# A change to a kernel

A Trainium2 kernel in raw Bass. Each change is traced through the code before it is run; then its result is given, and at the end why.

## The inputs

From the reference program:

~~~python
kernel_name = 'mk_xattn_ffn_d2_seqx_r4_1ad2f1'
~~~

The reference program's inputs, by name, type and shape:

~~~text
x: float32 [32, 256, 256]
ctx_768: float32 [32, 77, 192]
L0_xattn_Wq: float32 [256, 1024]
L0_xattn_Wk: float32 [192, 1024]
L0_xattn_Wv: float32 [192, 1024]
L0_xattn_Wo: float32 [1024, 256]
L0_xattn_bo: float32 [256]
L0_ffn_w_gate: int32 [768, 256]
L0_ffn_w_up: int32 [768, 256]
L0_ffn_w_down: int32 [256, 768]
L1_xattn_Wq: float32 [256, 1024]
L1_xattn_Wk: float32 [192, 1024]
L1_xattn_Wv: float32 [192, 1024]
L1_xattn_Wo: float32 [1024, 256]
L1_xattn_bo: float32 [256]
L1_ffn_rhs: float32 [256, 256]
~~~

## The kernel

This version passes the check below. Parts that the changes do not touch are left out, as marked.

~~~python
from contextlib import ExitStack
import numpy as np
import concourse.bass as bass
from concourse import mybir
ALU = mybir.AluOpType
ACT = mybir.ActivationFunctionType
F32 = mybir.dt.float32
F32R = mybir.dt.float32r
F16 = mybir.dt.float16
I32 = mybir.dt.int32
AX_X = mybir.AxisListType.X
P = 128
# ... lines 13 to 17 left out
INT8_MAX = 127.0
MAGIC = 1.5 * 2.0 ** 23
def xattn_ffn_kernel(nc, x, ctx, wq0, wk0, wv0, wo0, bo0, w_gate, w_up, w_down,
                     wq1, wk1, wv1, wo1, bo1, rhs, out):
    B, NQ, D = x.shape
# ... lines 23 to 25 left out
    QT = NQ // P
    KT = D // P
    MT = INNER // P
    HC = HID // P
# ... lines 30 to 35 left out
    NG = TOK // GRP
# ... lines 37 to 40 left out
    NB = 2 * B
# ... lines 42 to 48 left out
    with stack:
        def sb(name, shape, dt, where=stack):
            return where.enter_context(nc.sbuf_tensor(name, shape, dt))
        def sem(name):
            return stack.enter_context(nc.semaphore(name))
# ... lines 54 to 72 left out
        x_in, xn = (x_pair[:, i, :].rearrange("p (t d) -> p t d", d=D) for i in range(2))
        st1 = sb("st1", [P, QT, 6], F32)
        mv1 = sb("mv1", [P, QT, 2], F32)
        ve1 = sb("ve1", [P, QT], F32)
        rs1 = sb("rs1", [P, QT], F32)
# ... lines 78 to 84 left out
        nmr = [sb(f"nmr{i}", [P, QT], F32) for i in (1, 2, 3)]
# ... lines 86 to 134 left out
        s_x = sem("s_x")
        s_st, s_mv, s_ve, s_rs, s_xn = (sem(f"s_{a}") for a in ("st", "mv", "ve", "rs", "xn"))
# ... lines 137 to 169 left out
        s_kvf = sem("s_kvf")
# ... lines 171 to 174 left out
        KVT = 2 * KVL
        RING = 4
        assert KVT % RING == 0
        LATE_AT = ((0, 0), (0, 1), (0, 2), (0, 3), (1, 1), (1, 3), (2, 0), (2, 1))
        LATE = len(LATE_AT)
        LATE_BASE = NG * KVT - LATE
# ... lines 181 to 192 left out
        def kv_bank(j, kind, a):
            if kind == "k":
                return psum[:, 2 + j % RING, 0:HG]
            return psum[0:SUBV[a][1], 2 + j % RING, 0:512]
# ... lines 197 to 203 left out
        def after(eng, s, count):
            if not (isinstance(count, int) and count <= 0):
                eng.wait_ge(s, count)
# ... lines 207 to 209 left out
        s_xt, s_xh, s_xl = sem("s_xt"), sem("s_xh"), sem("s_xl")
        s_x16h, s_x16l, s_xd = sem("s_x16h"), sem("s_x16l"), sem("s_xd")
        s_q, s_qh, s_ql = sem("s_q"), sem("s_qh"), sem("s_ql")
        s_var = [sem(f"s_var{i}") for i in range(3)]
        s_inv = [sem(f"s_inv{i}") for i in range(3)]
        s_nmr = [sem(f"s_nmr{i}") for i in range(3)]
        s_stgo = [sem(f"s_stgo{i}") for i in range(3)]
        STORE_LATE = {(0, 3): 1, (1, 1): 2, (2, 1): 3, (2, 3): 4}
        x_src = [x.rearrange("b (t p) d -> b p t d", p=P), mid_d.rearrange("b (t p) d -> b p t d", p=P)]
        def home(b):
# ... lines 220 to 229 left out
        def turn_rows(sp, b, like):
            sp.wait_ge(s_x16l, b)
# ... lines 232 to 261 left out
        def normalise(act, dst, src, rs, k, s_done):
            for t in range(QT):
                act.activation(dst[:, t, :], src[:, t, :], ACT.Identity, scale=rs[:, t:t + 1],
                               bias=nmr[k][:, t:t + 1]).then_inc(s_done, 1)
        def cast_rows(act, b):
            act.wait_ge(s_xn, QT * (b + 1))
            after(act, s_xd, 16 * (b - 1))
            high(act, x16[:, :, 0, :], xn).then_inc(s_x16h, 1)
        def low(dve, dst, src, hi):
            return dve.tensor_tensor(dst, src, hi, ALU.subtract)
        def low_q(dve, i, src):
            return dve.scalar_tensor_tensor(out=qT_l[i][:, :, :], in0=src, scalar=Q_DOWN, in1=qT_h[i][:, :, :],
                                            op0=ALU.mult, op1=ALU.subtract)
        def normalise_rows(dve, k, dst, src, mv, rs, count, s_done):
            dve.wait_ge(s_inv[k], count)
            dve.sem_inc(s_stgo[k], 1)
            for t in range(QT):
                dve.tensor_scalar(dst[:, t, :], src[:, t, :], mv[:, t, 0:1], rs[:, t:t + 1], ALU.subtract,
                                  ALU.mult).then_inc(s_done, 1)
        def spreads(dve, src, st, s_done):
            for t in range(QT):
                dve.bn_stats(st[:, t, :], src[:, t, :]).then_inc(s_done, 1)
        def moments(dve, k, st, mv, ve, s_spread, s_done, b):
            dve.wait_ge(s_spread, QT * (b + 1))
            dve.sem_inc(s_stgo[k], 1)
            for t in range(QT):
# ... lines 288 to 303 stand in the diff
        WEIGHT_AT = {5: 2, 9: 3, 17: 4, 20: 5}
        INTS_FROM = (KVL + 18, KVL + 23, KVT + 18, KVT + 23, KVT + 43, KVT + 48)
        WEIGHTS_AFTER = {(1, 0, 2): 0, (1, 0, 3): 1, (1, 1, 4): 2, (2, 0, 0): 3, (2, 0, 3): 5}
        SPLIT_AT = {(0, 20): 0, (0, 23): 1, (1, 29): 0, (1, 33): 1, (2, 29): 0, (2, 33): 1}
        with nc.Block() as block:
            @block.sync
            def _(sp):
# ... lines 311 to 348 left out
                def store_keys(i, l, half):
                    sp.wait_ge(s_kvf, RING + i * KVT + l * KVL + (half + 1) * MT)
# ... lines 351 to 354 left out
                def store_values(i, l, t):
                    t0, rows = SUBV[t]
                    sp.wait_ge(s_kvf, RING + i * KVT + l * KVL + 2 * MT + (t + 1) * HALVES)
# ... lines 358 to 377 left out
                def load_rows(b):
                    sp.dma_start(x_in, batch_of(x_src[0], b)).then_inc(s_x, 16)
# ... lines 380 to 386 left out
                sp.wait_ge(s_xn, QT)
# ... lines 388 to 395 left out
                sp.wait_ge(s_xn, QT * 2)
# ... lines 397 to 402 left out
            def _(pool):
# ... lines 404 to 413 left out
                for done, j in ((0, 6), (3, 7)):
                    _, hi, lo, rows = kv_items[j]
                    pool.wait_ge(s_k[j], 16 * len(kv_items[j][0]))
                    pool.tensor_scalar(kv_raw[j], kv_raw[j], W_UP, None, ALU.mult).then_inc(s_kp, 1)
# ... lines 418 to 439 left out
                def paced(j):
                    pool.wait_ge(s_kvf, RING + j)
# ... lines 442 to 455 left out
                pool.wait_ge(s_mv, QT)
                pool.tensor_tensor(ve1[:, :], mv1[:, :, 1], eps[:, :], ALU.add).then_inc(s_ve, 1)
# ... lines 458 to 463 stand in the diff
                    act.wait_ge(s_k[j], 16 * len(kv_items[j][0]))
                    act.activation(kv_items[j][1], kv_raw[j], ACT.Copy, scale=W_UP).then_inc(s_kh, 1)
# ... lines 466 to 495 left out
                for i in range(NG):
                    for j, tile in enumerate(in_first_part(i)):
# ... lines 498 to 513 left out
                        if (i, j) == (NG - 1, 35):
                            act.wait_ge(s_nmr[0], 1)
# ... lines 516 to 518 left out
            def _(dve):
                def kv_low(j):
                    _, hi, lo, rows = kv_items[j]
                    dve.wait_ge(s_kh, j + 1)
                    dve.scalar_tensor_tensor(out=lo, in0=kv_raw[j][0:rows, :], scalar=W_UP, in1=hi[0:rows, :],
                                             op0=ALU.mult, op1=ALU.subtract).then_inc(s_kl, 1)
# ... lines 525 to 532 left out
                def split_group(g, part):
                    dve.wait_ge(s_cgh, 2 * (g - 1) + part + 1)
                    if part == 0:
                        low(dve, cx16[:, 1, :, :], cg[:, :, 0:P], cx16[:, 0, :, :]).then_inc(s_cgl, 1)
                    else:
                        low(dve, cx16[:, 2, :, DCR:P], cg[:, :, P:DC], cx16[:, 2, :, 0:DCR]).then_inc(s_cgl, 1)
                def low_tile(i, j, l, kind, a, b):
                    dve.wait_ge(s_kvh, i * KVT + j + 1)
                    dve.scalar_tensor_tensor(out=kv_place(1, kind, a, b), in0=kv_source(j, kind, a), scalar=O_DOWN,
                                             in1=kv_place(0, kind, a, b), op0=ALU.mult,
                                             op1=ALU.subtract).then_inc(s_kvf, 1)
# ... lines 544 to 561 left out
                def qo_low(k):
                    _, hi, lo, scale = qo_items[k]
                    dve.wait_ge(s_wh, k + 1)
                    dve.scalar_tensor_tensor(out=lo, in0=qo_raw[k], scalar=scale,
                                             in1=hi, op0=ALU.mult, op1=ALU.subtract).then_inc(s_wl, 1)
                def scales_of_rhs():
                    dve.wait_ge(s_rt, 1)
                    rt = psum[:, 0, :].rearrange("p (t d) -> p t d", d=D)
                    dve.tensor_reduce(r_amax[:, :], rt, AX_X, ALU.max, apply_absolute_value=True).then_inc(s_rq, 1)
                    dve.wait_ge(s_rq, 1)
                    dve.tensor_scalar(r_scale[:, :], r_amax[:, :], 1e-12, 1.0 / INT8_MAX, ALU.max,
                                      ALU.mult).then_inc(s_rq, 1)
# ... lines 574 to 580 left out
                def round_rhs():
                    dve.wait_ge(s_rq, 5)
                    dve.tensor_scalar(r_q2, r_q, -INT8_MAX, MAGIC, ALU.max, ALU.add).then_inc(s_rq, 1)
                    dve.wait_ge(s_rq, 6)
                    dve.tensor_scalar(r_q, r_q2, MAGIC, None, ALU.subtract).then_inc(s_rq, 1)
                def spread_scale(t):
# ... lines 587 to 590 left out
                    dve.tensor_scalar(r_sp, ident[:, :], 0.0, r_scale[:, t:t + 1], ALU.mult, ALU.add).then_inc(s_rq, 1)
# ... lines 592 to 594 left out
                for i in range(NG):
                    for j, tile in enumerate(in_first_part(i)):
# ... lines 597 to 619 left out
                        if (i, j) == (3, 16):
                            dve.wait_ge(s_x, 16)
                            spreads(dve, x_in, st1, s_st)
                            dve.wait_ge(s_st, QT)
                            for t in range(QT):
                                dve.bn_aggr(mv1[:, t, :], st1[:, t, :]).then_inc(s_mv, 1)
                        if (i, j) == (3, 18):
                            dve.wait_ge(s_rs, 1)
                            for t in range(QT):
                                dve.tensor_scalar(xn[:, t, :], x_in[:, t, :], mv1[:, t, 0:1], rs1[:, t:t + 1],
                                                  ALU.subtract, ALU.mult).then_inc(s_xn, 1)
                        if (i, j) == (3, 22):
                            dve.wait_ge(s_xh, 1)
                            low(dve, turned_rows(0, 1), FIRST.rearrange("p k (t q) -> p t k q", q=P),
                                turned_rows(0, 0)).then_inc(s_xl, 1)
                        if (i, j) == (3, 28):
                            dve.wait_ge(s_qh, 1)
                            low_q(dve, 0, RG[0]).then_inc(s_ql, 1)
                        if (i, j) == (3, 30):
# ... lines 639 to 646 stand in the diff
            def _(pe):
                def turn_half(n):
# ... lines 649 to 672 left out
                def tile_product(i, j, l, kind, a, b):
# ... lines 674 to 683 left out
                    pe.wait_ge(s_kvf, i * KVT + j + 1)
# ... lines 685 to 718 left out
                pe.sem_inc(s_kvf, RING)
                pe.wait_ge(s_z, 6)
                turn_half(0)
                for i in range(NG):
                    for j, tile in enumerate(in_first_part(i)):
# ... lines 724 to 736 left out
                        if (i, j) == (3, 20):
                            pe.wait_ge(s_rq, 11)
                            pe.wait_ge(s_xn, QT)
                            turn(pe, FIRST, xn).then_inc(s_xt, 1)
# ... lines 741 to 756 left out
        x1 = sb("x1", [P, QT, D], F32)
        st2, st3 = (sb(f"st{i}", [P, QT, 6], F32) for i in (2, 3))
        mv2, mv3 = (sb(f"mv{i}", [P, QT, 2], F32) for i in (2, 3))
        rs2, rs3 = (sb(f"rs{i}", [P, QT], F32) for i in (2, 3))
        ve2, ve3 = (sb(f"ve{i}", [P, QT], F32) for i in (2, 3))
        yn = sb("yn", [P, QT, D], F32)
        x2 = sb("x2", [P, QT, D], F32)
        x216 = sb("x216", [P, QT, 2, D], F16)
        x2T = sb("x2T", [P, QT, 2, KT, P], F16)
        th = sb("th", [P, 2, NQ], F32)
        sg = sb("sg", [P, 2, NQ], F32)
# ... lines 768 to 774 stand in the diff
        q_a = sb("q_a", [P, QT, D], F32)
        q_i = sb("q_i", [P, QT, D], F16)
# ... lines 777 to 789 left out
        s_st2, s_mv2, s_x2 = sem("s_st2"), sem("s_mv2"), sem("s_x2")
        s_st3, s_mv3, s_yn = sem("s_st3"), sem("s_mv3"), sem("s_yn")
        s_x216h, s_x216l, s_x2d = sem("s_x216h"), sem("s_x216l"), sem("s_x2d")
        s_g, s_th, s_sg, s_hf, s_hh = sem("s_g"), sem("s_th"), sem("s_sg"), sem("s_hf"), sem("s_hh")
        s_hlp, s_hld = sem("s_hlp"), sem("s_hld")
        s_d, s_yx, s_yd = sem("s_d"), sem("s_yx"), sem("s_yd")
        s_y, s_ys = sem("s_y"), sem("s_ys")
        s_am, s_ls, s_li, s_qa, s_qi = sem("s_am"), sem("s_ls"), sem("s_li"), sem("s_qa"), sem("s_qi")
        s_qt, s_qe, s_a1, s_ya, s_ysum, s_yo = (sem(f"s_{a}") for a in ("qt", "qe", "a1", "ya", "ysum", "yo"))
        mid_rows = mid_d.rearrange("b (t p) d -> b p t d", p=P)
        out_rows = out.rearrange("b (t p) d -> b p t d", p=P)
# ... lines 801 to 811 left out
        def weighed(like, u):
            return OV_END if (like, u) == (NB, UNITS - 1) else OV
        FAR = range(-3, 4)
        def layers(h):
            return {d: (h + d) // B if 0 <= h + d < NB else None for d in FAR}
        LOW_DVE = (1, 4)
        LOW_POOL = tuple(c for c in range(HC) if c not in LOW_DVE)
        def uses(lay):
            out = []
            for u in range(UNITS):
                if lay[(u + 2) // UNITS] is not None:
                    out.append(("q", u))
                if u == 0 and lay[-3] == 0:
                    out += [("gu", 4), ("gu", 5)]
# ... lines 826 to 836 stand in the diff
                        out.append(("gu", 1))
                    if lay[-2] == 1:
                        out.append(("turned_q", 0))
                if u == 3 and lay[-2] == 1:
                    out += [("quant", 0), ("quant", 1)]
                if u == 3 and lay[-2] == 0:
                    out += [("gu", 2), ("gu", 3)]
            return out
        def released(use, h):
# ... lines 846 to 852 left out
            if kind == "gu":
                return s_hf, HC * (h - 2 if k < 4 else h - 3) + k + 1
            if kind == "down":
# ... lines 856 to 887 left out
        with nc.Block() as block:
            @block.sync
            def _(sp):
# ... lines 891 to 894 left out
                def store_late_values(t):
                    t0, rows = SUBV[t]
                    sp.wait_ge(s_kvf, RING + LATE_BASE + (t - LATE_T + 1) * HALVES)
# ... lines 898 to 907 left out
                def turn_second_rows(b):
                    sp.wait_ge(s_x216l, b + 1)
                    after(sp, s_g, HC * b)
                    sp.dma_start_transpose(x2T[:, :, :, :, :].rearrange("p t r k q -> p (t r k) q"),
                                           x216[:, :, :, :].rearrange("p t r d -> p (t r d)")).then_inc(s_x2d, 16)
                def store_output(b):
                    sp.wait_ge(s_ysum, b + 1)
                    sp.dma_start(batch_of(out_rows, b), yo[:, :, :]).then_inc(s_yo, 16)
# ... lines 916 to 922 left out
                def body(h, like, lay, plan):
# ... lines 924 to 937 left out
                    for u in range(UNITS):
                        turning = lay[(u - 1) // UNITS] is not None
                        if u == 0 and lay[-1] is not None:
# ... lines 941 to 944 left out
                        if u == 0 and lay[0] is not None and like > 0:
                            sp.wait_ge(s_s, QT * n)
                            load_keys(sp, 1, h - lay[0] * B, lay[0])
                        if u == 2 and lay[1] is not None:
                            sp.wait_ge(s_s, QT * (n + 2))
# ... lines 950 to 957 stand in the diff
                            turn_rows(sp, h + 1, like + 1)
                        if u == 1 and lay[0] is not None:
                            after(sp, s_pv, n - 2)
                            load_values(0, at_own, lay[0])
                        if u == 3 and lay[0] is not None:
                            after(sp, s_pv, n)
                            load_values(1, at_own, lay[0])
                        if u == 3 and lay[-3] == 0:
                            sp.wait_ge(s_yn, QT * (h - 2))
# ... lines 967 to 972 stand in the diff
                            after(sp, s_xt, h + 3 - B)
                            sp.dma_start(xn, batch_of(n_rows, b_far)).then_inc(s_nl, 16)
                        if u == 3 and lay[3] == 0:
                            sp.wait_ge(s_xn, QT * (h + 3))
                            sp.dma_start(x_in[:, :, :], batch_of(x_src[0], b_first)).then_inc(s_x, 16)
# ... lines 978 to 984 left out
                for h in range(NB + 2):
# ... lines 986 to 991 left out
            def _(pe):
# ... lines 993 to 1024 left out
                def weigh_values(k, u, v_need, p_need, o):
# ... lines 1026 to 1028 left out
                    else:
                        pe.wait_ge(s_e, QT * UNITS * NB)
# ... lines 1031 to 1041 left out
                def gate_up(c, o):
                    for a, w in ((0, wgT), (1, wuT)):
                        oo = o[:, a, :].rearrange("p (t q) -> p t q", q=P)
                        terms = [(k, part) for k in range(KT) for part in range(2)]
                        for q, (k, part) in enumerate(terms):
                            last = product(pe, oo, w[:, k, c * P:(c + 1) * P], x2T[:, :, part, k, :], True,
                                           start=(q == 0), stop=(q == len(terms) - 1))
                    last.then_inc(s_g, 1)
                def down(t, o):
                    terms = [(c, hh) for c in range(HC) for hh in (hT_h, hT_l)]
                    for q, (c, hh) in enumerate(terms):
                        last = product(pe, o[:, 0, :], hh[:, c, t * P:(t + 1) * P], wdT[:, c, :], True, start=(q == 0),
                                       stop=(q == len(terms) - 1))
                    last.then_inc(s_d, 1)
# ... lines 1056 to 1060 left out
                def late_values(e):
                    if e >= 2:
                        pe.wait_ge(s_kvf, RING + LATE_BASE + e - 1)
# ... lines 1064 to 1071 left out
                def body(h, like, lay, plan):
                    n = UNITS * h
                    def bank(*use):
                        where, before = plan[use]
                        if before is not None:
                            pe.wait_ge(*released(before[0], h + before[1]))
                        return RG[where]
                    for u in range(UNITS):
                        three, four = lay[(u - 3) // UNITS], lay[-1]
                        if u == 0 and lay[-3] == 0:
# ... lines 1082 to 1091 stand in the diff
                            if u == 2 and lay[1] == 0:
                                pe.wait_ge(s_xd, 16 * (h + 1))
                            if u == 2 and lay[1] == 1:
                                pe.wait_ge(s_xl, h + 3 - B)
                            queries(pe, (u + 2) % UNITS, lay[(u + 2) // UNITS], like + (u + 2) // UNITS, bank("q", u), True)
                        if u == 3 and lay[-2] == 1:
# ... lines 1098 to 1114 stand in the diff
                            weigh_values(n + u - 3, (u - 3) % UNITS, 16 * (h + (u - 3) // UNITS + 1),
                                         32 * (h + (u - 3) // UNITS + 1), OV_END)
                        if four is not None:
# ... lines 1118 to 1123 stand in the diff
                        if three is not None and (like, u) != (NB, 2):
                            weigh_values(n + u - 3, (u - 3) % UNITS, 16 * (h + (u - 3) // UNITS + 1),
# ... lines 1126 to 1136 stand in the diff
            @block.scalar
            def _(act):
                def body(h, like, lay, plan):
                    n = UNITS * h
                    def bank(*use):
                        return RG[plan[use][0]]
                    def tanh_gate(c, b):
                        k = HC * b + c
                        act.wait_ge(s_g, k + 1)
                        after(act, s_sg, k - 1)
                        act.activation(th[:, c % 2, :], bank("gu", c)[:, 0, :], ACT.Tanh,
                                       scale=G_SCALE).then_inc(s_th, 1)
# ... lines 1149 to 1153 left out
                    def high_probabilities(v, t):
                        k = UNITS * (NB - 1) + v
                        act.wait_ge(s_p, QT * k + t + 1)
                        act.wait_ge(s_pt[(v - 2) % UNITS], 32 * (NB - 1 + v // 2))
# ... lines 1158 to 1165 left out
                    for u in range(UNITS):
                        if u == 0 and lay[-3] == 0:
# ... lines 1168 to 1175 stand in the diff
                            high_hidden(1, h - 2)
                        if lay[-1] is not None:
                            act.wait_ge(s_pv, n + u - 3)
                            high(act, oT_h[u % 2][:, :, :], weighed(like, u)).then_inc(s_oh, 1)
                        if (like, u) == (NB, 0):
                            high_probabilities(2, 1)
                            high_probabilities(3, 0)
                        if (like, u) == (NB, 1):
                            high_probabilities(3, 1)
                        if late_tile(like, u) is not None:
# ... lines 1186 to 1188 left out
                            act.wait_ge(s_kv, LATE_BASE + e + 1)
                            high(act, late_place(0, e), late_bank(e), O_DOWN).then_inc(s_kvh, 1)
                        if u == 2 and lay[-2] == 1 and like <= NB:
                            act.wait_ge(s_li, h - 1 - B)
                            after(act, s_qi, h - 2 - B)
                            for t in range(QT):
                                act.activation(q_a[:, t, :], x2[:, t, :], ACT.Copy, scale=linv[:, t:t + 1],
                                               bias=MAGIC).then_inc(s_qa, 1)
                        if u == 0 and lay[-3] == 0:
                            tanh_gate(4, h - 3)
                        if u == 1 and lay[-3] == 0:
                            high_hidden(4, h - 3)
                        if lay[(u + 1) // UNITS] is not None:
# ... lines 1202 to 1204 left out
                        if u == 1 and lay[-3] == 0:
                            tanh_gate(5, h - 3)
                        if lay[0] is not None:
                            exponentials(n + u, u % 2, 0)
                        if u == 1 and lay[1] == 1:
# ... lines 1210 to 1219 stand in the diff
                            act.wait_ge(s_nmr[2], h - 2)
                            act.wait_ge(s_ys, 16 * (h - 2))
                            normalise(act, yn, y, rs3, 2, s_yn)
                        if u == 3 and lay[-2] == 0:
# ... lines 1224 to 1229 stand in the diff
                            act.wait_ge(s_x2, QT * (h - 1))
                            after(act, s_x2d, 16 * (h - 2))
                            high(act, x216[:, :, 0, :], x2[:, :, :]).then_inc(s_x216h, 1)
                        if u == 2 and lay[-2] == 0:
                            tanh_gate(1, h - 2)
# ... lines 1235 to 1238 left out
            def _(dve):
                def body(h, like, lay, plan):
                    n = UNITS * h
                    def bank(*use):
                        return RG[plan[use][0]]
                    def sigmoid_gate(c, b):
                        dve.wait_ge(s_th, HC * b + c + 1)
                        dve.scalar_tensor_tensor(out=sg[:, c % 2, :], in0=th[:, c % 2, :], scalar=1.0,
                                                 in1=bank("gu", c)[:, 0, :], op0=ALU.add,
                                                 op1=ALU.mult).then_inc(s_sg, 1)
                    def hidden(c, b):
                        o = bank("gu", c)
                        dve.wait_ge(s_sg, HC * b + c + 1)
                        if c == 1:
                            after(dve, s_hlp, len(LOW_POOL) * b)
                        elif c >= 2 and c - 2 in LOW_POOL:
                            dve.wait_ge(s_hlp, len(LOW_POOL) * b + LOW_POOL.index(c - 2) + 1)
                        dve.scalar_tensor_tensor(out=hf[:, c % 2, :], in0=o[:, 1, :], scalar=HID_SCALE,
                                                 in1=sg[:, c % 2, :], op0=ALU.mult, op1=ALU.mult).then_inc(s_hf, 1)
                    def low_hidden(c, b):
                        dve.wait_ge(s_hh, HC * b + c + 1)
                        low(dve, hT_l[:, c, :], hf[:, c % 2, :], hT_h[:, c, :]).then_inc(s_hld, 1)
                    def out_rows(t):
                        dve.wait_ge(s_d, QT * (h - 3) + t + 1)
                        dve.wait_ge(s_yx, h - 2)
                        dve.scalar_tensor_tensor(out=y[:, t, :], in0=bank("down", t)[:, 0, :], scalar=FFN_SCALE,
# ... lines 1265 to 1271 stand in the diff
                    def maxima(k, i, t):
                        dve.wait_ge(s_s, QT * k + t + 1)
                        dve.tensor_reduce(nmax[i][:, t, :], SC[:, t, :].rearrange("p (h k) -> p h k", k=NK), AX_X,
                                          ALU.max, negate=True).then_inc(s_m, 1)
                    def reciprocals(k, i, t):
                        dve.wait_ge(s_e, QT * k + t + 1)
                        dve.reciprocal(rden[i][:, t, :], den[i][:, t, :]).then_inc(s_r, 1)
                    for u in range(UNITS):
# ... lines 1280 to 1292 stand in the diff
                            low_rows(dve, h + 2)
                        if lay[(u - 1) // UNITS] is not None:
                            reciprocals(n + u - 1, (u - 1) % 2, 1)
                        if lay[0] is not None:
# ... lines 1297 to 1308 stand in the diff
                        if u == 2 and lay[-2] == 1:
                            dve.wait_ge(s_qa, QT * (h - 1 - B))
                            after(dve, s_qt, h - 2 - B)
                            dve.tensor_scalar(q_i[:, :, :], q_a[:, :, :], MAGIC + INT8_MAX, MAGIC,
                                              ALU.min, ALU.subtract).then_inc(s_qi, 1)
                        if lay[0] is not None:
                            maxima(n + u, u % 2, 1)
                        if u == 0 and lay[-2] == 1:
                            dve.wait_ge(s_x1, h - 1)
                            spreads(dve, x1, st2, s_st2)
                            moments(dve, 1, st2, mv2, ve2, s_st2, s_mv2, h - 2)
                        if u == 0 and like == NB + 1:
                            for t in range(QT):
# ... lines 1322 to 1332 stand in the diff
                            dve.wait_ge(s_end, 2)
                            for t in range(QT):
                                dve.tensor_scalar(q_a[:, t, :], x2[:, t, :], step_n[:, t:t + 1], MAGIC, ALU.mult,
                                                  ALU.add).then_inc(s_qa, 1)
                        if late_tile(like, u) is not None:
                            e = late_tile(like, u)
                            dve.wait_ge(s_kvh, LATE_BASE + e + 1)
# ... lines 1340 to 1380 stand in the diff
                            dve.tensor_tensor(x_res[:, :, :], x_res[:, :, :], bias, ALU.add).then_inc(s_xb, 1)
                        if u == 2 and lay[-2] == 1:
                            dve.wait_ge(s_qt, h - 1 - B)
                            after(dve, s_a1, QT * (h - 2 - B))
                            dve.tensor_scalar(qiT[:, :, :], as_f16(bank("turned_q", 0)), -INT8_MAX, None,
                                              ALU.max).then_inc(s_qe, 1)
                        if u == 2 and lay[-3] == 0:
                            out_rows(1)
                        if u == 0 and lay[-3] == 0:
                            hidden(4, h - 3)
                        if u == 3 and lay[-2] == 0:
                            sigmoid_gate(2, h - 2)
# ... lines 1393 to 1403 stand in the diff
                            dve.tensor_tensor(yo[:, :, :], ya[:, :, :], x1[:, :, :], ALU.add).then_inc(s_ysum, 1)
                        if u == 2 and lay[-3] == 0:
                            dve.wait_ge(s_yd, QT * (h - 2))
                            spreads(dve, y, st3, s_st3)
                        if u == 2 and lay[-2] == 0:
                            sigmoid_gate(1, h - 2)
                        if u == 2 and lay[-2] == 0:
                            hidden(1, h - 2)
                        if u == 3 and lay[-1] is not None:
                            dve.wait_ge(s_oa, h)
                            dve.wait_ge(s_xb, h)
                            after(dve, s_x2, QT * (h - 1))
# ... lines 1416 to 1419 left out
                            dve.scalar_tensor_tensor(out=x1[:, :, :], in0=OA, scalar=O_DOWN, in1=x_res[:, :, :],
                                                     op0=ALU.mult, op1=ALU.add).then_inc(s_x1, 1)
                bodies(dve, body, (1, 2))
            @block.gpsimd
            def _(pool):
                def body(h, like, lay, plan):
                    def low_hidden(c, b):
                        pool.wait_ge(s_hh, HC * b + c + 1)
                        pool.tensor_tensor(hT_l[:, c, :], hf[:, c % 2, :], hT_h[:, c, :],
                                           ALU.subtract).then_inc(s_hlp, 1)
                    def weights_of(b, v, t):
# ... lines 1431 to 1435 left out
                        pool.tensor_tensor(pr[:, t, :, :], ex[i][:, t, :, :], r, ALU.mult).then_inc(s_p, 1)
# ... lines 1437 to 1450 left out
                    for u in range(UNITS):
                        if u == 0 and lay[-3] == 0:
                            low_hidden(2, h - 3)
# ... lines 1454 to 1457 left out
                        if (like, u) == (NB - 1, 3):
                            weights_of(h, 2, 1)
                        elif (like, u) == (NB, 0):
# ... lines 1461 to 1463 left out
                        elif lay[(u - 1) // UNITS] is not None:
                            probabilities(h + (u - 1) // UNITS, (u - 1) % UNITS, 1,
                                          (5, h - 3) if u == 1 and lay[-3] == 0 else None)
                        elif u == 1 and lay[-3] == 0:
                            low_hidden(5, h - 3)
                        if u == 0 and lay[-3] == 0:
                            low_hidden(3, h - 3)
                        if u == 3 and lay[-2] == 0:
                            after(pool, s_y, 16 * (h - 1))
# ... lines 1473 to 1487 stand in the diff
                            inverse(pool, 1, ve2, rs2, h)
                for h in range(NB + 2):
# ... lines 1490 to 1494 left out
def kernel(**inputs):
# ... lines 1496 to 1501 left out
    for name in _INS:
        a = _np.ascontiguousarray(inputs[name])
        arrays[f"in_{name}_dram"] = a
        args.append(nc.dram_tensor(f"in_{name}_dram", a.shape, _mybir.dt.from_np(a.dtype), kind="ExternalInput").ap())
    for i, (shape, dtype) in enumerate(_OUTS):
        dt = _mybir.dt.from_np(_np.dtype(dtype))
        args.append(nc.dram_tensor(f"out_{i}_dram", shape, dt, kind="ExternalOutput").ap())
# ... lines 1509 to 1511 left out
~~~

## The check

Each version is built for the chip and then run in the instruction-level simulator with its race detector on. The run must end, and the outputs must be finite and agree with the reference within bounds. A version can fail by a data race, a semaphore race, a deadlock, NaN or inf, wrong values, a read of memory that it has not written, or a refusal by the build. The simulator fills memory that was never written with NaN and refuses most reads of bytes that still belong to an earlier tile.

## Change 1, to the kernel above

~~~diff
--- before.py
+++ after.py
@@ -288,16 +288,16 @@
                 dve.bn_aggr(mv[:, t, :], st[:, t, :]).then_inc(s_done, 1)
             dve.wait_ge(s_done, QT * (b + 1))
             dve.tensor_scalar(ve[:, :], mv[:, :, 1], EPS, None, ALU.add).then_inc(s_var[k], 1)
-        def shift(dve, k, mv, rs, count):
-            dve.wait_ge(s_inv[k], count)
-            dve.scalar_tensor_tensor(out=nmr[k][:, :], in0=mv[:, :, 0], scalar=-1.0, in1=rs[:, :],
-                                     op0=ALU.mult, op1=ALU.mult).then_inc(s_nmr[k], 1)
         def low_rows(dve, b):
             dve.wait_ge(s_x16h, b)
             low(dve, x16[:, :, 1, :], xn, x16[:, :, 0, :]).then_inc(s_x16l, 1)
         def inverse(pool, k, ve, rs, count):
             pool.wait_ge(s_var[k], count)
             pool.tensor_tensor(rs[:, :], ve[:, :], half_neg[:, :], ALU.pow).then_inc(s_inv[k], 1)
+        def shift(pool, k, mv, rs, count):
+            pool.wait_ge(s_inv[k], count)
+            pool.scalar_tensor_tensor(out=nmr[k][:, :], in0=mv[:, :, 0], scalar=-1.0, in1=rs[:, :],
+                                      op0=ALU.mult, op1=ALU.mult).then_inc(s_nmr[k], 1)
         CONVERT_AT = {(1, 16): 0, (1, 20): 1, (1, 42): 2, (1, 46): 3, (2, 16): 4, (2, 20): 5}
         QO_AT = {(0, 43): 0, (0, 47): 1, (1, 6): 2, (1, 24): 3, (1, 50): 4, (2, 6): 5, (2, 24): 6, (3, 41): 7}
         QO_LOW_AT = {(i, j + 1): k for (i, j), k in QO_AT.items()}
@@ -458,6 +458,7 @@
                 pool.wait_ge(s_ve, 1)
                 pool.tensor_tensor(rs1[:, :], ve1[:, :], half_neg[:, :], ALU.pow).then_inc(s_rs, 1)
                 inverse(pool, 0, ve1, rs1, 1)
+                shift(pool, 0, mv1, rs1, 1)
             @block.scalar
             def _(act):
                 def kv_high(j):
@@ -639,8 +640,6 @@
                             dve.wait_ge(s_x, 32)
                             spreads(dve, x_in, st1, s_st)
                             moments(dve, 0, st1, mv1, ve1, s_st, s_mv, 1)
-                        if (i, j) == (3, 33):
-                            shift(dve, 0, mv1, rs1, 1)
                         if (i, j) == (3, 37):
                             low_rows(dve, 1)
             @block.tensor
@@ -768,7 +767,7 @@
         hf = sb("hf", [P, 2, NQ], F32)
         hT_h = sb("hT_h", [P, HC, NQ], F16)
         hT_l = sb("hT_l", [P, HC, NQ], F16)
-        am = sb("am", [P, QT], F32)
+        am = sb("am", [P, QT, 2], F32)
         am_n, step_n = sb("am_n", [P, QT], F32), sb("step_n", [P, QT], F32)
         lsc = sb("lsc", [P, QT], F32)
         linv = sb("linv", [P, QT], F32)
@@ -826,11 +825,11 @@
                 if u == 1:
                     if lay[1] == 1:
                         out.append(("turned_x", 0))
-                    if lay[-2] == 0:
-                        out.append(("gu", 0))
                 if u == 2:
                     if lay[-3] == 0:
                         out.append(("down", 0))
+                    if lay[-2] == 0:
+                        out.append(("gu", 0))
                     if lay[-3] == 0:
                         out.append(("down", 1))
                     if lay[-2] == 0:
@@ -950,8 +949,6 @@
                             load_keys(sp, 0, h + 1 - lay[1] * B, lay[1])
                         if turning:
                             turn_probabilities(n + u - 1, (u - 1) % UNITS, 0)
-                        if u == 0 and lay[-2] == 0:
-                            turn_second_rows(h - 2)
                         if u == 0 and lay[-3] == 1:
                             store_output(h - 3 - B)
                         if u == 0 and lay[1] == 0 and like >= 4:
@@ -967,6 +964,8 @@
                             sp.dma_start(batch_of(n_rows, b_mid), yn[:, :, :]).then_inc(s_ys, 16)
                         if turning:
                             turn_probabilities(n + u - 1, (u - 1) % UNITS, 1)
+                        if u == 1 and lay[-2] == 0:
+                            turn_second_rows(h - 2)
                         if u == 2 and lay[2] == 1:
                             sp.wait_ge(s_ys, 16 * (h + 4 - B))
                             after(sp, s_x16l, B - 1 if h + 2 == B else 0)
@@ -1082,10 +1081,6 @@
                             gate_up(4, bank("gu", 4))
                         if lay[0] is not None:
                             scores(n + u, u, 32 * (h + 1))
-                        if u == 2 and lay[-3] == 0:
-                            pe.wait_ge(s_hlp, len(LOW_POOL) * (h - 2))
-                            pe.wait_ge(s_hld, len(LOW_DVE) * (h - 2))
-                            down(0, bank("down", 0))
                         if u == 3 and lay[-2] == 0:
                             gate_up(2, bank("gu", 2))
                         if ("q", u) in plan:
@@ -1098,17 +1093,20 @@
                             pe.wait_ge(s_qe, h - 1 - B)
                             for t in range(QT):
                                 quantised(t, bank("quant", t))
+                        if u == 2 and lay[-3] == 0:
+                            pe.wait_ge(s_hlp, len(LOW_POOL) * (h - 2))
+                            pe.wait_ge(s_hld, len(LOW_DVE) * (h - 2))
+                            down(0, bank("down", 0))
+                        if u == 2 and lay[-2] == 0:
+                            pe.wait_ge(s_x2d, 16 * (h - 1))
+                            if like == 2:
+                                pe.wait_ge(s_kvf, RING + LATE_BASE + LATE - 1)
+                            gate_up(0, bank("gu", 0))
                         if u == 0 and lay[-3] == 0:
                             gate_up(5, bank("gu", 5))
                         if u == 1 and lay[1] == 1:
                             pe.wait_ge(s_nl, 16 * (h + 2 - B))
                             turn(pe, bank("turned_x", 0), xn).then_inc(s_xt, 1)
-                        if u == 2 and lay[-3] == 0:
-                            down(1, bank("down", 1))
-                        if u == 2 and lay[-2] == 0:
-                            if like == 2:
-                                pe.wait_ge(s_kvf, RING + LATE_BASE + LATE)
-                            gate_up(1, bank("gu", 1))
                         if u == 3 and lay[-2] == 0:
                             gate_up(3, bank("gu", 3))
                         if (like, u) == (NB, 2):
@@ -1118,6 +1116,12 @@
                             if u == 0:
                                 after(pe, s_x1, h - 1)
                             project(n + u - 4, u, four)
+                        if u == 2 and lay[-3] == 0:
+                            down(1, bank("down", 1))
+                        if u == 2 and lay[-2] == 0:
+                            if like == 2:
+                                pe.wait_ge(s_kvf, RING + LATE_BASE + LATE)
+                            gate_up(1, bank("gu", 1))
                         if u == 2 and lay[-2] == 1:
                             pe.wait_ge(s_qi, h - 1 - B)
                             turn(pe, as_f16(bank("turned_q", 0)), q_i).then_inc(s_qt, 1)
@@ -1126,11 +1130,6 @@
                                          32 * (h + (u - 3) // UNITS + 1), OV)
                         if (like, u) in LATE_AT:
                             late_values(LATE_AT.index((like, u)))
-                        if u == 1 and lay[-2] == 0:
-                            pe.wait_ge(s_x2d, 16 * (h - 1))
-                            if like == 2:
-                                pe.wait_ge(s_kvf, RING + LATE_BASE + LATE - 1)
-                            gate_up(0, bank("gu", 0))
                 for j in range(NT):
                     pe.wait_ge(s_wd[j], 16 * len(turned[j][1]))
                 bodies(pe, body, (1, 1))
@@ -1168,8 +1167,6 @@
                             high_hidden(3, h - 3)
                         if u == 3 and lay[2] == 0:
                             cast_rows(act, h + 2)
-                        if u == 2 and lay[-2] == 0:
-                            tanh_gate(0, h - 2)
                         if u == 3 and lay[-2] == 0:
                             high_hidden(0, h - 2)
                         if u == 3 and lay[-2] == 0:
@@ -1210,10 +1207,6 @@
                             act.wait_ge(s_xt, h + 3 - B)
                             high(act, turned_rows(like + 1, 0),
                                  bank("turned_x", 0).rearrange("p k (t q) -> p t k q", q=P)).then_inc(s_xh, 1)
-                        if u == 2 and lay[2] == 0:
-                            act.wait_ge(s_nmr[0], h + 2)
-                            act.wait_ge(s_x16l, h + 1)
-                            normalise(act, xn, x_in, rs1, 0, s_xn)
                         if u == 3 and lay[-2] == 0:
                             tanh_gate(2, h - 2)
                         if u == 3 and lay[-3] == 0:
@@ -1224,6 +1217,12 @@
                             tanh_gate(3, h - 2)
                         if lay[0] is not None:
                             exponentials(n + u, u % 2, 1)
+                        if u == 2 and lay[-2] == 0:
+                            tanh_gate(0, h - 2)
+                        if u == 2 and lay[2] == 0:
+                            act.wait_ge(s_nmr[0], h + 2)
+                            act.wait_ge(s_x16l, h + 1)
+                            normalise(act, xn, x_in, rs1, 0, s_xn)
                         if u == 1 and lay[-3] == 0:
                             high_hidden(5, h - 3)
                         if u == 0 and lay[-2] == 0:
@@ -1265,7 +1264,7 @@
                                                  in1=y[:, t, :], op0=ALU.mult, op1=ALU.add).then_inc(s_yd, 1)
                     def quantising_scale(g):
                         dve.wait_ge(s_am, g + 1)
-                        dve.tensor_scalar(lsc[:, :], (am_n if like == NB + 1 else am)[:, :], 1e-12, 1.0 / INT8_MAX, ALU.max,
+                        dve.tensor_scalar(lsc[:, :], am_n[:, :] if like == NB + 1 else am[:, :, 0], 1e-12, 1.0 / INT8_MAX, ALU.max,
                                           ALU.mult).then_inc(s_ls, 1)
                         dve.wait_ge(s_ls, g + 1)
                         dve.reciprocal(linv[:, :], lsc[:, :]).then_inc(s_li, 1)
@@ -1280,13 +1279,6 @@
                         if u == 0 and lay[-2] == 0:
                             dve.wait_ge(s_x1, h - 1)
                             spreads(dve, x1, st2, s_st2)
-                        if u == 2 and lay[2] == 0:
-                            dve.wait_ge(s_x, 16 * (h + 3))
-                            spreads(dve, x_in, st1, s_st)
-                        if u == 2 and lay[2] == 0:
-                            moments(dve, 0, st1, mv1, ve1, s_st, s_mv, h + 2)
-                        if u == 2 and lay[-2] == 0:
-                            sigmoid_gate(0, h - 2)
                         if u == 3 and lay[-3] == 0:
                             moments(dve, 2, st3, mv3, ve3, s_st3, s_mv3, h - 3)
                         if u == 3 and lay[2] == 0:
@@ -1297,12 +1289,6 @@
                             maxima(n + u, u % 2, 0)
                         if u == 0 and lay[-2] == 0:
                             moments(dve, 1, st2, mv2, ve2, s_st2, s_mv2, h - 2)
-                        if u == 2 and lay[-2] == 0:
-                            hidden(0, h - 2)
-                        if u == 2 and lay[-3] == 0:
-                            out_rows(0)
-                        if u == 2 and lay[2] == 0:
-                            shift(dve, 0, mv1, rs1, h + 2)
                         if lay[-1] is not None:
                             dve.wait_ge(s_oh, n + u - 3)
                             low(dve, oT_l[u % 2][:, :, :], weighed(like, u), oT_h[u % 2][:, :, :]).then_inc(s_ol, 1)
@@ -1322,11 +1308,11 @@
                                 dve.tensor_scalar(x2[:, t, :], x1[:, t, :], mv2[:, t, 0:1], None,
                                                   ALU.subtract).then_inc(s_x2, 1)
                             dve.wait_ge(s_x2, QT * (h - 1))
-                            dve.tensor_reduce(am[:, :], x2[:, :, :], AX_X, ALU.max,
+                            dve.tensor_reduce(am[:, :, 0], x2[:, :, :], AX_X, ALU.max,
                                               apply_absolute_value=True).then_inc(s_end, 1)
                             dve.wait_ge(s_end, 1)
                             dve.wait_ge(s_inv[1], h - 1)
-                            dve.tensor_tensor(am_n[:, :], am[:, :], rs2[:, :], ALU.mult).then_inc(s_am, 1)
+                            dve.tensor_tensor(am_n[:, :], am[:, :, 0], rs2[:, :], ALU.mult).then_inc(s_am, 1)
                             quantising_scale(h - 2 - B)
                             dve.wait_ge(s_li, h - 1 - B)
                             dve.tensor_tensor(step_n[:, :], linv[:, :], rs2[:, :], ALU.mult).then_inc(s_end, 1)
@@ -1340,41 +1326,55 @@
                             dve.scalar_tensor_tensor(out=late_place(1, e), in0=late_bank(e), scalar=O_DOWN,
                                                      in1=late_place(0, e), op0=ALU.mult,
                                                      op1=ALU.subtract).then_inc(s_kvf, 1)
-                        if u == 1 and lay[-3] == 0:
-                            low_hidden(4, h - 3)
-                        if u == 1 and lay[-3] == 0:
-                            sigmoid_gate(5, h - 3)
-                        if u == 3 and lay[-3] == 0:
-                            shift(dve, 2, mv3, rs3, h - 2)
-                        if u == 1 and lay[-3] == 0:
-                            hidden(5, h - 3)
                         if u == 0 and lay[-2] == 0:
                             normalise_rows(dve, 1, x2, x1, mv2, rs2, h - 1, s_x2)
                         if u == 3 and lay[-2] == 0:
                             low_hidden(1, h - 2)
                         if u == 0 and lay[-3] == 0:
                             sigmoid_gate(4, h - 3)
+                        if u == 2 and lay[2] == 0:
+                            dve.wait_ge(s_x, 16 * (h + 3))
+                            spreads(dve, x_in, st1, s_st)
+                        if u == 2 and lay[2] == 0:
+                            moments(dve, 0, st1, mv1, ve1, s_st, s_mv, h + 2)
+                        if u == 2 and lay[0] is not None and lay[-2] == 0:
+                            reciprocals(n + u, u % 2, 0)
                         if lay[(u + 1) // UNITS] is not None:
                             dve.wait_ge(s_qh, n + u + 2)
                             low_q(dve, (u + 1) % 2, RG[(u + 1) % 2]).then_inc(s_ql, 1)
+                        if u == 2 and lay[-3] == 0:
+                            out_rows(0)
+                        if u == 2 and lay[-2] == 0:
+                            sigmoid_gate(0, h - 2)
+                        if u == 2 and lay[-2] == 0:
+                            hidden(0, h - 2)
+                        if u == 1 and lay[-2] == 0:
+                            dve.wait_ge(s_x216h, h - 1)
+                            low(dve, x216[:, :, 1, :], x2[:, :, :], x216[:, :, 0, :]).then_inc(s_x216l, 1)
+                        if u == 1 and lay[-3] == 0:
+                            sigmoid_gate(5, h - 3)
+                        if u == 1 and lay[-3] == 0:
+                            hidden(5, h - 3)
+                        if u == 1 and lay[-3] == 0:
+                            low_hidden(4, h - 3)
+                        if u == 0 and lay[-2] == 1 and like <= NB:
+                            normalise_rows(dve, 1, x2, x1, mv2, rs2, h - 1, s_x2)
+                        if u == 1 and lay[-2] == 1 and like <= NB:
+                            dve.wait_ge(s_x2, QT * (h - 1))
+                            dve.tensor_reduce(am[:, :, 0], x2[:, :, :], AX_X, ALU.max,
+                                              apply_absolute_value=True).then_inc(s_am, 1)
+                            quantising_scale(h - 2 - B)
                         if u == 3 and lay[-2] == 1:
                             for t in range(QT):
                                 dve.wait_ge(s_a1, QT * (h - 2 - B) + t + 1)
                                 dve.scalar_tensor_tensor(out=ya[:, t, :], in0=bank("quant", t)[:, 0, :],
                                                          scalar=lsc[:, t:t + 1], in1=rhs_sb[:, :], op0=ALU.mult,
                                                          op1=ALU.mult).then_inc(s_ya, 1)
-                        if u == 1 and lay[-2] == 1 and like <= NB:
-                            normalise_rows(dve, 1, x2, x1, mv2, rs2, h - 1, s_x2)
                         if u == 1 and lay[1] == 1:
                             dve.wait_ge(s_xh, h + 3 - B)
                             low(dve, turned_rows(like + 1, 1),
                                 bank("turned_x", 0).rearrange("p k (t q) -> p t k q", q=P),
                                 turned_rows(like + 1, 0)).then_inc(s_xl, 1)
-                        if u == 1 and lay[-2] == 1 and like <= NB:
-                            dve.wait_ge(s_x2, QT * (h - 1))
-                            dve.tensor_reduce(am[:, :], x2[:, :, :], AX_X, ALU.max,
-                                              apply_absolute_value=True).then_inc(s_am, 1)
-                            quantising_scale(h - 2 - B)
                         if u == 2 and lay[-1] == 1:
                             dve.wait_ge(s_xr, 16 * h)
                             bias = bo_b[lay[-1]][:, :].unsqueeze(1).to_broadcast([P, QT, D])
@@ -1393,11 +1393,8 @@
                             hidden(2, h - 2)
                             sigmoid_gate(3, h - 2)
                             hidden(3, h - 2)
-                        if lay[0] is not None:
+                        if lay[0] is not None and not (u == 2 and lay[-2] == 0):
                             reciprocals(n + u, u % 2, 0)
-                        if u == 0 and lay[-2] == 0:
-                            dve.wait_ge(s_x216h, h - 1)
-                            low(dve, x216[:, :, 1, :], x2[:, :, :], x216[:, :, 0, :]).then_inc(s_x216l, 1)
                         if u == 3 and lay[-2] == 1:
                             dve.wait_ge(s_ya, QT * (h - 1 - B))
                             after(dve, s_yo, 16 * (h - 2 - B))
@@ -1473,15 +1470,17 @@
                             after(pool, s_yn, QT * (h - 2))
                             pool.wait_ge(s_x1, h - 1)
                             pool.tensor_copy(y[:, :, :], x1[:, :, :]).then_inc(s_yx, 1)
-                        if u == 1 and lay[2] == 0:
-                            inverse(pool, 0, ve1, rs1, h + 2)
                         if (like, u) == (NB - 1, 3):
                             weights_of(h, 3, 0)
                             low_of(h, 2, 1)
                         elif lay[0] is not None:
                             probabilities(h, u, 0)
+                        if u == 1 and lay[2] == 0:
+                            inverse(pool, 0, ve1, rs1, h + 2)
+                            shift(pool, 0, mv1, rs1, h + 2)
                         if u == 2 and lay[-3] == 0:
                             inverse(pool, 2, ve3, rs3, h - 2)
+                            shift(pool, 2, mv3, rs3, h - 2)
                         if u == 2 and lay[-2] == 0:
                             low_hidden(0, h - 2)
                         if u == 3 and lay[-1] is not None:
~~~

### Trace

1. Inventory in diff order.
- `shift` moves from `dve` to `pool`: `nmr`, `mv`, `rs`, `s_inv`, `s_nmr`. Pool's prologue gains one call. The (3,33) DVE call goes.
- `am` becomes [P, QT, 2] and is used as `am[:, :, 0]`.
- `uses`: `("gu", 0)` moves from u=1 to u=2, between `down 0` and `down 1`.
- SP: `turn_second_rows` moves from u=0 to u=1.
- PE: `down(0)` goes behind the queries; `gate_up(0)` moves to u=2; `down(1)` and `gate_up(1)` go behind `project`.
- ACT: `tanh_gate(0)` and the xn `normalise` go behind the second `exponentials`.
- DVE: x_in statistics, gate 0, `out_rows(0)`, gate 5, `low_hidden(4)`, x216 low, the x2 normalise and the `am` reduction with `quantising_scale` for layer 1 and one `reciprocals` move. The two body shifts go.
- Pool: `inverse(0)` goes behind `probabilities(h, 1, 0)`, and shifts follow inverses 0 and 2.

2. Is the new Pool instruction legal? `pool.scalar_tensor_tensor(out=nmr[k][:, :], in0=mv[:, :, 0], scalar=-1.0, in1=rs[:, :]...)` has fp32 SBUF operands of [P, QT], so the PSUM ban does not touch it. The printed Pool code uses `tensor_scalar`, `tensor_tensor` and `tensor_copy`, never this one. The Trainium skill does not say whether GPSIMD has this instruction. The risk of a refusal stays open.

3. Is `shift` ordered on Pool? GPSIMD cores do not wait for each other, but `pool.wait_ge(s_inv[k], count)` waits for the power's completion. `mv` is complete because `moments` waits for `s_done` before it raises `s_var`, which `inverse` awaits. RAW closes.

4. May Pool overwrite `nmr[0]` while ACT reads it? In body h, count h+2: `s_var[0]` needs `s_x >= 16*(h+3)`. The previous body's load waited for `s_xn >= QT*(h+2)`, so the previous ACT normalise is complete. The same chain runs through `s_nmr`, so the old shift has read `mv1` before `bn_aggr` rewrites it. For the prologue, count 1 follows `s_x >= 32`, and ACT at (NG-1, 35) waits for `s_nmr[0] >= 1`.

5. For `nmr[2]`, the next `spreads(y)` needs `s_yd`, which needs `s_yx`; Pool's y copy waits for `s_yn`, which followed `s_nmr[2]`. Both `mv3` and `nmr[2]` close there.

6. Does Pool at u=1 block a cycle? It waits for `s_var[0] >= h+2`, raised by DVE deep in u=2. Take h=3, n=12. Before that DVE does `reciprocals(13, t=1)`, `maxima(14, ...)`, `low` of oT and possibly x2 work. Scores 14 is PE's first work at u=2. It needs q low 15 from DVE u=1. The oT low needs `s_pv >= 11`, from the `weigh_values(10)` of PE u=1. None needs Pool past `probabilities(h, 1, 0)`. ACT's exponentials 14 reuse set 0, and Pool finished unit 12, t=1, before its wait. No cycle.

7. Pool's inverse 2 at u=2 waits for DVE `moments(2)` at u=3. DVE reaches it after `hidden(1)`, which awaits only `s_hlp >= 4*b`, the previous batch. `hidden(2)` awaits Pool's low 0 but comes after those moments. Closed.

8. PSUM plan against PE. At u=2 the list reads q, down 0, gu 0, down 1, gu 1, turned_q. PE now issues the queries, `down(0)`, `gate_up(0)`, project, `down(1)`, `gate_up(1)`, turned_q: the same order. DVE consumes `low_q`, `out_rows(0)`, gate 0, `out_rows(1)`, gate 1. Even with all four in one region each release comes in DVE order: `s_yd`, then `s_hf`. The planner and `late_bank` are left out.

9. At like=2 gate 0 waits for `LATE - 1` tiles and gate 1 for all. In body 2 `lay[-3]` is None, so gu 0 is still the first non-query use after u=1 unless turned_x appears. A changed region would be left-out code; the order in that body gives no reason for one.

10. Counts of the gates: for h=3, batch 0 gives gates 4, 5 at u=0, then batch 1 gates 0 and 1 at u=2, then 2 and 3. PE's `s_g`, ACT's `s_th`, DVE's `s_sg` and `s_hf` all keep 4, 5, 0, 1, 2, 3.

11. Is `hf[:, 0]` free for `hidden(0, h-2)`, which has no `s_hlp` wait? Its last readers are ACT's high 4 and DVE's `low_hidden(4)`. The latter waits for `s_hh`, which covers ACT's read, and it now sits at u=1 behind `hidden(5)`; its own read is covered by `s_hld`, which PE awaits before `down(0)`, and DVE's `out_rows(0)` awaits `s_d` ahead of `hidden(0)`. `hidden(5)` writes half 1 after `s_hlp` covers low 3, which Pool issues at u=0. Closed.

12. x2T: SP waits at u=1 for `s_x216l >= h-1`. DVE raises it at u=1 after ACT's u=0 cast. Its `after(sp, s_g, HC * b)` with b=h-2 needs gate 5 of h-3, a PE u=0 instruction. `gate_up(0)` waits for `s_x2d >= 16*(h-1)` at u=2. DVE's path to the low does not need a later SP transfer. x2 is not rewritten until the next u=0.

13. x2 for layer 1 is now written at u=0. Could ACT still read the old x2 for `q_a`? DVE waited for `s_qa >= QT*(h-2-B)` at the previous body's u=2. In the first such body the old reader is the x216 cast, covered by `s_x216h`. `s_inv[1] >= h-1` comes from Pool's wait at the previous u=3, met by DVE's moments earlier in this u=0.

14. `am`: every printed reader and writer uses column 0; the conditional gives [P, QT] either way, matching `lsc`. Column 1 is never read. The buffer grows by 4*QT bytes, small.

15. ACT: exponentials 1 at u=2 needs `maxima(..., 1)`, issued before DVE waits for `s_th`. Tanh 0 needs gate 0, whose predecessor `down(0)` needs Pool's low 5, issued before inverse 0. Normalise xn then meets Pool's `s_nmr[0]`. Closed.

16. `reciprocals` at u=2 runs at exactly one of two places: the second condition is the negation of the first where `lay[0]` is set. It waits for `s_e` of exponentials t=0, which sits ahead of `tanh_gate(0)` on ACT, so no wait on a later DVE step arises.

17. Weighing: no printed ordering is lost and no cycle was found. The riskiest new access is Pool's read of `mv1`/`rs1` and write of `nmr[0]`, closed by `pool.wait_ge(s_inv[k], count)` and the `s_xn` wait before the x_in load. What remains is whether the build takes `scalar_tensor_tensor` on Pool. The forecast is a pass, with refusal as the main alternative.

Verdict before the run: it passes the check (chance of passing: 62 in 100).

### Result

The version was refused by the build.

~~~text
ValueError: I-333: Engine Pool is invalid for TensorScalarPtr instruction. Must be DVE. A scalar_tensor_tensor runs only on the Vector engine (DVE), and the compiler refuses the program. Use nc.vector.scalar_tensor_tensor
  line 1508, in kernel: xattn_ffn_kernel(nc, *args)
  line 402, in xattn_ffn_kernel: @block.gpsimd
  line 461, in _: shift(pool, 0, mv1, rs1, 1)
  line 299, in shift: pool.scalar_tensor_tensor(out=nmr[k][:, :], in0=mv[:, :, 0], scalar=-1.0, in1=rs[:, :],
~~~

## Trying a fix

Step 2 left the instruction's legality open; the build answers it. I-333 says `scalar_tensor_tensor` runs only on DVE. The change turned `dve.scalar_tensor_tensor` in `shift` into `pool.scalar_tensor_tensor` (line 299). The first call, `shift(pool, 0, mv1, rs1, 1)` at line 461, is refused; the two body calls use the same helper. Lines 402 and 1508 only enclose it. A repair can form -mean * rs on Pool from instructions that printed Pool code already uses: an immediate `tensor_scalar` by -1.0, then a `tensor_tensor` product. The product reads `nmr[k]`, so it must wait for the negation as well as for the power. Both can count on `s_inv[k]`: for k 0 and 2 its only printed waiter is `shift`. `s_nmr[k]` then keeps one increment per call, and ACT's waits stand.

~~~diff
--- before.py
+++ after.py
@@ -296,7 +296,7 @@
             pool.tensor_tensor(rs[:, :], ve[:, :], half_neg[:, :], ALU.pow).then_inc(s_inv[k], 1)
         def shift(pool, k, mv, rs, count):
-            pool.wait_ge(s_inv[k], count)
-            pool.scalar_tensor_tensor(out=nmr[k][:, :], in0=mv[:, :, 0], scalar=-1.0, in1=rs[:, :],
-                                      op0=ALU.mult, op1=ALU.mult).then_inc(s_nmr[k], 1)
+            pool.tensor_scalar(nmr[k][:, :], mv[:, :, 0], -1.0, None, ALU.mult).then_inc(s_inv[k], 1)
+            pool.wait_ge(s_inv[k], 2 * count)
+            pool.tensor_tensor(nmr[k][:, :], nmr[k][:, :], rs[:, :], ALU.mult).then_inc(s_nmr[k], 1)
         CONVERT_AT = {(1, 16): 0, (1, 20): 1, (1, 42): 2, (1, 46): 3, (2, 16): 4, (2, 20): 5}
         QO_AT = {(0, 43): 0, (0, 47): 1, (1, 6): 2, (1, 24): 3, (1, 50): 4, (2, 6): 5, (2, 24): 6, (3, 41): 7}
~~~

Each call of `inverse` and `shift` for k 0 or 2 now raises `s_inv[k]` twice, so `2 * count` covers exactly the power and the negation. The negation needs only `mv`, already covered by the `s_var[k]` wait in `inverse`. No semaphore or buffer is added, and negating first keeps the value. The risks are a left-out wait on `s_inv[0]` or `s_inv[2]`, and an ordering fault of the large move that the refusal hid. A pass is likelier. Chance of passing: 77 in 100.

The patched version passed the check.

The pass confirms that the build takes both Pool forms and that `2 * count` on `s_inv[k]` orders the product after the negation. The patch cures the fault for the check; the patched version was not run on a chip. `shift` stays on Pool, and the only cost in the code is a second instruction per call. No other printed Pool code uses the refused form. The run does not test the moved hunks one by one.

## Why change 1 failed

The rule that decides the case is the builder's: a `scalar_tensor_tensor` is accepted on the Vector engine alone, whatever its operands. Legal dtype, shape and memory do not help, because the pairing of instruction and engine is what is checked. In the kernel before the change, `shift` was issued with `dve`, and that protected it.

On a chip. The build refuses this version, so no program exists and nothing reaches a chip.

On a chip. The build refuses this version, so no program exists and nothing reaches a chip.

The trace in hindsight. Step 2 reached the right place and then left it. It checked dtype, shape and the PSUM ban, noted that Pool's printed code uses `tensor_scalar`, `tensor_tensor` and `tensor_copy` but "never this one", and left the refusal open; step 17 still forecast a pass, and the verdict put it at 62 in 100. The printed code leans the other way: each printed `scalar_tensor_tensor` of the kernel before the change is on `dve`. That pattern warned, though only the builder's rule settles it.

Step 13 is also incomplete. For the first layer-1 body it names only the x216 cast as the old reader of `x2`, but DVE's own `low` reads it too and now stands at u=1. DVE queue order is not by itself a completion wait. The order comes through other engines: SP's transpose waits for `s_x216l`, `gate_up(0)` waits for `s_x2d`, `tanh_gate(0)` for `s_g`, and DVE's `sigmoid_gate(0)` for `s_th` at u=2, ahead of the next body. The patched version leaves those lines alone, and it passed.

To carry over. When a change moves an instruction to another engine, check that the engine accepts that instruction form as well as its operands: `scalar_tensor_tensor` is refused on Pool.
